# A change to a kernel

A Trainium2 kernel in raw Bass. Each change is traced through the code before it is run; then its result is given, and at the end why.

## The inputs

From the reference program:

~~~python
kernel_name = 'mk_dlrm_tower_d1_rec_r8_6da897'
~~~

The reference program's inputs, by name, type and shape:

~~~text
dense_ctx: float32 [2048, 16]
ids: int32 [2048, 39]
tbl_0: float32 [125000, 16]
tbl_1: float32 [125000, 16]
tbl_2: float32 [1250, 16]
tbl_3: float32 [125000, 16]
tbl_4: float32 [1000, 16]
tbl_5: float32 [1250, 16]
tbl_6: float32 [12500, 16]
tbl_7: float32 [1000, 16]
tbl_8: float32 [1000, 16]
tbl_9: float32 [125000, 16]
tbl_10: float32 [1250, 16]
tbl_11: float32 [1250, 16]
tbl_12: float32 [12500, 16]
tbl_13: float32 [1000, 16]
tbl_14: float32 [12500, 16]
tbl_15: float32 [1000, 16]
tbl_16: float32 [125000, 16]
tbl_17: float32 [125000, 16]
tbl_18: float32 [12500, 16]
tbl_19: float32 [12500, 16]
tbl_20: float32 [125000, 16]
tbl_21: float32 [1000, 16]
tbl_22: float32 [12500, 16]
tbl_23: float32 [12500, 16]
tbl_24: float32 [125000, 16]
tbl_25: float32 [12500, 16]
tbl_26: float32 [12500, 16]
tbl_27: float32 [12500, 16]
tbl_28: float32 [1250, 16]
tbl_29: float32 [12500, 16]
tbl_30: float32 [1000, 16]
tbl_31: float32 [1250, 16]
tbl_32: float32 [12500, 16]
tbl_33: float32 [1250, 16]
tbl_34: float32 [1000, 16]
tbl_35: float32 [12500, 16]
tbl_36: float32 [1000, 16]
tbl_37: float32 [1000, 16]
tbl_38: float32 [125000, 16]
W_top1: float32 [272, 512]
b_top1: float32 [512]
W_top2: float32 [512, 256]
b_top2: float32 [256]
W_top3: float32 [256, 1]
L0_rec_w0: float32 [39, 39, 128]
L0_rec_w1: float32 [39, 64, 128]
L0_rec_w2: float32 [39, 64, 128]
L0_rec_b0: float32 [128]
L0_rec_b1: float32 [128]
L0_rec_b2: float32 [128]
~~~

## The kernel

This version passes the check below. Parts that the changes do not touch are left out, as marked.

~~~python
from contextlib import ExitStack
import concourse.bass as bass
from concourse import mybir
P = 128
B = 2048
F = 39
D = 16
S = 128
HALF = S // 2
BT = B // P
LANES = 4
Q = D // LANES
CHUNK = LANES * P
CHUNKS = BT * Q
PARTS = 3
ROT = 3
ROWS0 = ROT * F
ROTATIONS = list(range(1, (F + 1) // 2)) + [0]
# ... lines 19 to 31 stand in the diff
DENSE = 16
M1 = H1 // P
M2 = H2 // P
NB = 512
VOCAB = [125000, 125000, 1250, 125000, 1000, 1250, 12500, 1000, 1000, 125000, 1250, 1250, 12500, 1000, 12500,
         1000, 125000, 125000, 12500, 12500, 125000, 1000, 12500, 12500, 125000, 12500, 12500, 12500, 1250,
         12500, 1000, 1250, 12500, 1250, 1000, 12500, 1000, 1000, 125000]
ALU = mybir.AluOpType
ACT = mybir.ActivationFunctionType
F32 = mybir.dt.float32
BF16 = mybir.dt.bfloat16
# ... lines 43 to 70 stand in the diff
        def sb(name, shape, dt=F32):
            return ctx.enter_context(nc.sbuf_tensor(name, shape, dt))
        def ps(name, shape, dt=F32):
# ... lines 74 to 80 stand in the diff
        w2_sb = sb("w2_sb", [P, 2 * len(WHOLE2), S])
        w_hi = sb("w_hi", [P, NS, 2, S], F32R)
        w_lo = sb("w_lo", [P, NS, 2, S], F32R)
        cb_sb = sb("cb_sb", [P, 3])
        wt3_sb = sb("wt3_sb", [P, M2])
        bt1_sb = sb("bt1_sb", [P, M1])
        bt2_sb = sb("bt2_sb", [P, M2])
        ids_sb = sb("ids_sb", [P, F], I32)
        emb = sb("emb", [P, F, D])
        parts = sb("parts", [P, D, PARTS * F], BF16)
        x0parts = sb("x0parts", [PARTS * F, CHUNK], BF16)
        x0stack = sb("x0stack", [P, CHUNK])
        x0rep = sb("x0rep", [P, TWICE + I1, 2, CHUNK])
        prod = sb("prod", [P, PRODS, 2, CHUNK])
        hi = sb("hi", [P, SPLITS, 2, CHUNK], F32R)
        lo = sb("lo", [P, SPLITS, 2, CHUNK], F32R)
        direct = sb("direct", [P, 2, 2, CHUNK])
        lanesum = sb("lanesum", [P, 2, CHUNK // 2])
        logit = sb("logit", [P, 2, B])
        ps_sel = ps("ps_sel", [P, 2, CHUNK])
        maps1 = ps("maps1", [P, CHUNK])
        maps2 = ps("maps2", [P, CHUNK])
# ... lines 103 to 121 stand in the diff
        s_mlp_c = sem("s_mlp_c")
        s_mlp_w = sem("s_mlp_w")
        s_store = sem("s_store")
        s_rep = [sem(f"s_rep{j}") for j in range(I1)]
        s_gather = sem("s_gather")
        s_w0 = sem("s_w0")
        s_whi = sem("s_whi")
        s_wlo = sem("s_wlo")
        s_step = sem("s_step")
# ... lines 131 to 136 stand in the diff
        s_hi = sem("s_hi")
        s_lov = sem("s_lov")
        s_log = sem("s_log")
        s_used = sem("s_used")
        s_maps1 = sem("s_maps1")
        s_maps2 = sem("s_maps2")
        s_direct0 = sem("s_direct0")
        s_direct1 = sem("s_direct1")
        s_direct2 = sem("s_direct2")
        s_add = sem("s_add")
        s_sum = sem("s_sum")
        s_h1 = sem("s_h1")
        s_h1r = sem("s_h1r")
        s_h2 = sem("s_h2")
        s_h2r = sem("s_h2r")
        s_y = sem("s_y")
        s_yc = sem("s_yc")
        s_out = sem("s_out")
        CIN_LOADS = 8
# ... lines 156 to 196 stand in the diff
                        sp.dma_start(pair(parity, j)[HALF * i:HALF * (i + 1), :, :],
                                     rows[None, :, :].broadcast_to([HALF, 2, CHUNK])).then_inc(s_rep[j], 16)
            def load_ids(t):
                sp.wait_ge(s_gather, 16 * F * t)
                sp.nop(nofuse=True)
                sp.dma_start(ids_sb[:, :], ids[bass.ds(t, 1), :, :].rearrange("o p f -> (o p) f")) \
                    .then_inc(s_ids, 16)
            def step(t, q):
                replicate(Q * t + q + 1, (q + 1) % 2)
            sp.dma_start(ids_sb[:, :], ids[0]).then_inc(s_ids, 16)
            for dst, src in ((stage, w_split.rearrange("p (k g) m -> p k g m", g=2)),
                             (stage0[:, 0, :, :], w0a), (stage0[:, 1, :, :], w0b),
                             (sel_sb, sel), (ident_sb[:, :], ident), (w1_sb[:, :, :], w1_whole),
                             (w2_sb[:, :, :], w2_whole), (cb_sb[:, :], cin_bias)):
                sp.dma_start(dst, src).then_inc(s_cin_w, 16)
            for dst, src in ((wt3_sb[:, :], wt3), (bt1_sb[:, :], bt1), (bt2_sb[:, :], bt2)):
                sp.dma_start(dst, src).then_inc(s_mlp_c, 16)
            load_ids(1)
            sp.wait_ge(s_wlo, 1)
            replicate(0, 0)
            step(0, 0)
            step(0, 1)
            with sp.Fori(0, BT - 2) as t:
                load_ids(t + 2)
                for q in range(2, Q):
                    step(t, q)
                for q in range(2):
                    step(t + 1, q)
            for q in range(2, Q):
# ... lines 226 to 235 stand in the diff
            sp.dma_start(out.rearrange("b o -> o b"), y_sb).then_inc(s_out, 16)
            sp.wait_ge(s_out, 16)
        @block.gpsimd
        def _(pool):
            def gather(t, fields):
                for f in fields:
                    pool.indirect_dma_start(
                        emb[:, f, :], None, tables[f][:, :],
                        bass.IndirectOffsetOnAxis(ap=ids_sb[:, f:f + 1], axis=0)).then_inc(s_gather, 16)
            def lane_sums(t, q):
                c, half = Q * t + q, CHUNK // 2
                r = direct[:, q % 2, :, :]
                pool.wait_ge(s_direct0, c + 1)
                pool.wait_ge(s_direct1, c + 1)
                pool.wait_ge(s_direct2, c + 1)
                done = ADDS * t + (2 * q - 1 if q else 0)
                wait_past(pool, s_add, done)
                if q == 0:
                    pool.tensor_tensor(lanesum[:, :, :], r[:, :, 0:half], r[:, :, half:], ALU.add) \
                        .then_inc(s_add, 1)
                    pool.wait_ge(s_add, done + 1)
                else:
                    pool.tensor_tensor(lanesum[:, :, :], lanesum[:, :, :], r[:, :, 0:half], ALU.add) \
                        .then_inc(s_add, 1)
                    pool.wait_ge(s_add, done + 1)
                    pool.tensor_tensor(lanesum[:, :, :], lanesum[:, :, :], r[:, :, half:], ALU.add) \
                        .then_inc(s_add, 1)
                    pool.wait_ge(s_add, done + 2)
                pool.sem_inc(s_sum, 1)
# ... lines 265 to 291 stand in the diff
            quarters = [range(F * i // 4, F * (i + 1) // 4) for i in range(4)]
            pool.wait_ge(s_ids, 16)
            gather(0, range(F))
            step(0, 0, 1, range(0, F // 2))
            step(0, 1, 1, range(F // 2, F))
            with pool.Fori(0, BT - 2) as t:
                step(t, 2, t + 2, quarters[0])
                step(t, 3, t + 2, quarters[1])
                step(t + 1, 0, t + 2, quarters[2])
                step(t + 1, 1, t + 2, quarters[3])
            step(BT - 2, 2)
# ... lines 303 to 309 stand in the diff
            def split(t):
                dve.wait_ge(s_gather, 16 * F * (t + 1))
                for i in range(PARTS):
                    part = parts[:, :, F * i:F * (i + 1)].rearrange("p d f -> p f d")
                    if i:
                        dve.wait_ge(s_step, 5 * t + 2 * i)
                    nc.vector.tensor_copy(part, emb[:, :, :]).then_inc(s_step, 1)
                    dve.wait_ge(s_step, 5 * t + 2 * i + 1)
                    if i < PARTS - 1:
# ... lines 319 to 374 stand in the diff
            dve.wait_ge(s_whi, 1)
            nc.vector.tensor_tensor(w_lo[:, :, :, :], stage, w_hi[:, :, :, :].bitcast(F32),
                                    ALU.subtract).then_inc(s_wlo, 1)
            split(0)
# ... lines 379 to 395 stand in the diff
                act.wait_ge(s_xt, n + 1)
# ... lines 397 to 406 stand in the diff
                    nc.scalar.activation(maps[at:at + HALF, :], z[rows:rows + HALF, :], ACT.Relu,
                                         bias=cb_sb[rows:rows + HALF, layer:layer + 1]).then_inc(done, 1)
# ... lines 409 to 459 stand in the diff
                    act.wait_ge(s_h1, M1 * n + m + 1)
                    if m == 0:
                        wait_past(act, s_h2, M2 * n)
                    nc.scalar.activation(hidden[:, m, :], ps_h1[m], ACT.Relu,
                                         bias=bt1_sb[:, m:m + 1]).then_inc(s_h1r, 1)
                for m, z in enumerate((ps_z0, ps_z1)):
                    act.wait_ge(s_h2, M2 * n + m + 1)
                    if m == 0:
                        wait_past(act, s_y, n)
                    nc.scalar.activation(hidden[:, M1 + m, :], z[:, :], ACT.Relu,
                                         bias=bt2_sb[:, m:m + 1]).then_inc(s_h2r, 1)
                act.wait_ge(s_y, n + 1)
                nc.scalar.activation(y_sb[0:1, bass.ds(NB * n, NB)], ps_z2[0:1, :], ACT.Copy).then_inc(s_yc, 1)
            mlp(0)
            with act.Fori(1, B // NB) as n:
                mlp(n)
# ... lines 476 to 560 stand in the diff
            pe.wait_ge(s_direct2, CHUNKS)
            def mlp(n):
                cols = bass.ds(NB * n, NB)
                wait_past(pe, s_h1r, M1 * n)
                for m in range(M1):
                    ms = slice(P * m, P * (m + 1))
                    for k in range(2):
                        nc.tensor.matmul(ps_h1[m], wt1_sb[:, k, ms], logit[:, k, cols], start=k == 0, stop=False)
                    nc.tensor.matmul(ps_h1[m], wt1d_sb[:, ms], dense_sb[:, cols], start=False, stop=True) \
                        .then_inc(s_h1, 1)
                wait_past(pe, s_h2r, M2 * n)
                for m, z in enumerate((ps_z0, ps_z1)):
                    for k in range(M1):
                        pe.wait_ge(s_h1r, M1 * n + k + 1)
                        last = nc.tensor.matmul(z[:, :], wt2_sb[:, k, P * m:P * (m + 1)], hidden[:, k, :],
                                                start=k == 0, stop=k == M1 - 1)
                    last.then_inc(s_h2, 1)
                wait_past(pe, s_yc, n)
                for k in range(M2):
                    pe.wait_ge(s_h2r, M2 * n + k + 1)
                    last = nc.tensor.matmul(ps_z2[0:1, :], wt3_sb[:, k:k + 1], hidden[:, M1 + k, :],
                                            start=k == 0, stop=k == M2 - 1)
                last.then_inc(s_y, 1)
            mlp(0)
            with pe.Fori(1, B // NB) as n:
                mlp(n)
def kernel(**inputs):
    import ml_dtypes
    import numpy as np
    import concourse.bacc as bacc
    from concourse.bass_utils import run_bass_kernel_spmd as run
    f32 = np.float32
    x = {k: np.asarray(v) for k, v in inputs.items()}
    w0 = x["L0_rec_w0"]
    w0a, w0b = np.zeros((P, T0, S), f32), np.zeros((P, T0, S), f32)
    sel = np.zeros((PARTS * F, 2 * I0, P), ml_dtypes.bfloat16)
    h = np.arange(F)
    rows = [part * F for part in range(PARTS)]
    for i in range(ROT):
        for r0 in rows:
            sel[r0 + h, 0, i * F + h] = 1
    for n, r in enumerate(ROTATIONS):
        t, i = divmod(n, ROT)
        k = (h + r) % F
        w0a[i * F + h, t] = w0[h, k]
        if r:
            w0b[i * F + h, t] = w0[k, h]
        for r0 in rows:
            sel[r0 + k, 1 + t, i * F + h] = 1
    def pairs(w):
        full = np.zeros((2 * T1, HALF, S), f32)
        full[:F] = w
        return np.ascontiguousarray(full.reshape(T1, P, S).transpose(1, 0, 2))
    swap = np.r_[HALF:S, 0:HALF]
    w1, w2 = pairs(x["L0_rec_w1"][:, :, swap]), pairs(x["L0_rec_w2"])
    def tiles(w, items):
        return np.ascontiguousarray(w[:, [2 * j + i for j in items for i in range(2)]])
    cin_bias = np.stack([x["L0_rec_b0"], x["L0_rec_b1"][swap], x["L0_rec_b2"]], axis=1)
    wt1 = x["W_top1"][np.r_[swap, S:S + S + DENSE]]
    arrays = {
        "ids": np.ascontiguousarray(x["ids"].reshape(BT, P, F)),
        "dense_t": np.ascontiguousarray(x["dense_ctx"].T),
        "sel": sel,
        "ident": np.eye(P, dtype=ml_dtypes.bfloat16),
        "w0a": w0a,
        "w0b": w0b,
        "w1_whole": tiles(w1, WHOLE1),
        "w2_whole": tiles(w2, WHOLE2),
        "w_split": np.concatenate([tiles(w1, SPLIT1), tiles(w2, SPLIT2)], axis=1),
        "cin_bias": np.ascontiguousarray(cin_bias),
        "wt1": np.ascontiguousarray(wt1),
        "bt1": np.ascontiguousarray(x["b_top1"].reshape(M1, P).T),
        "wt2": x["W_top2"],
        "bt2": np.ascontiguousarray(x["b_top2"].reshape(M2, P).T),
        "wt3": np.ascontiguousarray(x["W_top3"].reshape(M2, P).T),
    }
    tables = {f"tbl_{f}": x[f"tbl_{f}"] for f in range(F)}
    nc = bacc.Bacc("TRN2", target_bir_lowering=False, num_devices=1)
    def dram(name, a):
        return nc.dram_tensor(name, a.shape, mybir.dt.from_np(a.dtype), kind="ExternalInput").ap()
    tbl_aps = [dram(f"tbl_{f}", tables[f"tbl_{f}"]) for f in range(F)]
    aps = {name: dram(name, a) for name, a in arrays.items()}
    out = nc.dram_tensor("out", (B, 1), F32, kind="ExternalOutput").ap()
    x0rows = nc.dram_tensor("x0rows", (2, 2 * T1, CHUNK), F32, kind="Internal").ap()
# ... lines 645 to 648 left out
~~~

## The check

Each version is built for the chip and then run in the instruction-level simulator with its race detector on. The run must end, and the outputs must be finite and agree with the reference within bounds. A version can fail by a data race, a semaphore race, a deadlock, NaN or inf, wrong values, a read of memory that it has not written, or a refusal by the build. The simulator fills memory that was never written with NaN and refuses most reads of bytes that still belong to an earlier tile.

## Change 1, to the kernel above

~~~diff
--- before.py
+++ after.py
@@ -19,13 +19,17 @@
 T0 = -(-len(ROTATIONS) // ROT)
 T1 = (F + 1) // 2
 I0 = (T0 + 1) // 2
+TILES0 = [tuple(range(2 * j, min(2 * j + 2, T0))) for j in range(I0)]
 I1 = T1 // 2
-TWICE = 4
 PRODS = 6
 SPLITS = 6
+X0_PLACE = 4
 SPLIT_PLACE = 7
-SELECT_PLACE = 5
-STACK_PLACE = 9
+STACK_PLACE = 6
+SELECT_STACK_PLACE = 1
+SELECT_AHEAD = 5
+GATHER_PLACE = 0
+SUM_PLACE = 7
 LAG = 3
 H1 = 512
 H2 = 256
@@ -43,28 +47,53 @@
 I32 = mybir.dt.int32
 F32R = mybir.dt.float32r
 WHOLE, V, G = "whole", "V", "G"
-KINDS1 = [G, V, G, WHOLE, V, G, V, G, WHOLE]
-KINDS2 = [G, V, G, V, WHOLE, G, V, G, V]
-LAYER1 = [(1, j, kind) for j, kind in enumerate([WHOLE] + KINDS1)]
+KINDS1 = [G, V, G, WHOLE, G, V, G, V, G, WHOLE]
+KINDS2 = [G, V, G, V, WHOLE, G, V, WHOLE, G, WHOLE]
+HEAD2 = 7
+LAYER1 = [(1, j, kind) for j, kind in enumerate(KINDS1)]
 LAYER0 = [(0, j, WHOLE) for j in range(I0)]
-LAYER2 = [(2, j, kind) for j, kind in enumerate([WHOLE] + KINDS2)]
-ITEMS = LAYER1 + LAYER0 + LAYER2
-LAST_ITEMS = LAYER1 + LAYER2
+LAYER2 = [(2, j, kind) for j, kind in enumerate(KINDS2)]
+HEAD, TAIL = LAYER2[:HEAD2], LAYER2[HEAD2:]
+MIDDLE = [TAIL[0], LAYER0[0], TAIL[1], LAYER0[1], TAIL[2], LAYER0[2], LAYER0[3]]
+ITEMS = LAYER1 + MIDDLE + HEAD
+FIRST_ITEMS = LAYER1 + LAYER0 + HEAD
+LAST_ITEMS = LAYER1 + TAIL + HEAD + TAIL
+TWICE = len(TAIL)
 def count(items, kinds):
     return sum(kind in kinds for _, _, kind in items)
 NI = len(ITEMS)
 NS = count(ITEMS, (V, G))
-NV = count(ITEMS, (V,))
-NG = count(ITEMS, (G,))
-SPLIT_AT = [k for k, (_, _, kind) in enumerate(ITEMS) if kind != WHOLE]
 WHOLE1, WHOLE2 = ([j for _, j, kind in layer if kind == WHOLE] for layer in (LAYER1, LAYER2))
 SPLIT1, SPLIT2 = ([j for _, j, kind in layer if kind != WHOLE] for layer in (LAYER1, LAYER2))
-assert I0 % 2 == 0 and Q % 2 == 0 and NI % PRODS == 0 and NS * Q % SPLITS == 0
+ALL = (WHOLE, V, G)
+assert Q % 2 == 0 and NI % PRODS == 0 and NS * Q % SPLITS == 0 and len(TAIL) == 3
 def wait_past(eng, sem, value):
     if not isinstance(value, int) or value > 0:
         eng.wait_ge(sem, value)
-def first_item(c):
-    return I0 + NI * c
+def before(c, kinds=ALL):
+    start = count(LAYER0, kinds)
+    if isinstance(c, int) and c == 0:
+        return start
+    return start + count(FIRST_ITEMS, kinds) + count(ITEMS, kinds) * (c - 1)
+def items_of(c):
+    if isinstance(c, int):
+        return LAYER0 if c < 0 else FIRST_ITEMS if c == 0 else LAST_ITEMS if c == CHUNKS - 1 else ITEMS
+    return ITEMS
+def upto(c, k, kinds=ALL):
+    own = count(items_of(c)[:k + 1], kinds)
+    return own if isinstance(c, int) and c < 0 else before(c, kinds) + own
+def at(c, layer, j, late=False):
+    where = [k for k, item in enumerate(items_of(c)) if item[:2] == (layer, j)]
+    return where[-1 if late else 0]
+def back(c, k, n, kinds=ALL):
+    while True:
+        for i in range(k - 1, -1, -1):
+            n -= items_of(c)[i][2] in kinds
+            if n == 0:
+                return c, i
+        if isinstance(c, int) and c < 0:
+            return None
+        c, k = c - 1, len(items_of(c - 1))
 def dlrm_tower(nc, tables, ids, dense_t, sel, ident, w0a, w0b, w1_whole, w2_whole, w_split, cin_bias, wt1, bt1, wt2, bt2, wt3,
                x0rows, out):
     with ExitStack() as ctx:
@@ -74,7 +103,8 @@
             return ctx.enter_context(nc.psum_tensor(name, shape, dt))
         def sem(name):
             return ctx.enter_context(nc.semaphore(name))
-        sel_buf = sb("sel_buf", [P, I0 * P])
+        wt2_sb = sb("wt2_sb", [P, M1, H2])
+        sel_buf = sb("sel_buf", [P, (T0 + 1) // 2 * P])
         ident_sb = sb("ident_sb", [P, P], BF16)
         w0_sb = sb("w0_sb", [P, T0, S])
         w1_sb = sb("w1_sb", [P, 2 * len(WHOLE1), S])
@@ -103,19 +133,19 @@
         ps_z0 = ps("ps_z0", [P, CHUNK])
         ps_z1 = ps("ps_z1", [P, CHUNK])
         ps_z2 = ps("ps_z2", [P, CHUNK])
-        ps_xt = ps("ps_xt", [P, CHUNK], BF16)
+        ps_x = ps("ps_x", [P, CHUNK])
         sel_sb = sel_buf[0:PARTS * F, :].bitcast(BF16).rearrange("p (g m) -> p g m", m=P)
         stage0 = prod[:, 0:2, :, :].rearrange("p a b n -> p (a b n)")[:, 0:2 * T0 * S] \
             .rearrange("p (a g m) -> p a g m", a=2, m=S)
         stage = x0rep[:, 0:5, :, :].rearrange("p a b n -> p (a b n)")[:, 0:NS * 2 * S] \
             .rearrange("p (k g m) -> p k g m", g=2, m=S)
-        once = x0rep[:, TWICE:2 * TWICE, :, :].rearrange("p a b n -> p (a b n)")
+        once = x0rep[:, I1 - TWICE:I1, :, :].rearrange("p a b n -> p (a b n)")
         dense_sb = once[0:DENSE, 0:B]
         wt1_sb = once[:, B:B + 2 * H1].rearrange("p (k m) -> p k m", k=2)
-        wt2_sb = once[:, B + 2 * H1:B + 2 * H1 + M1 * H2].rearrange("p (k m) -> p k m", k=M1)
         wt1d_sb = sel_buf[0:DENSE, 0:H1]
-        hidden = x0rep[:, 2 * TWICE:, :, :].rearrange("p a b n -> p (a b) n")
+        hidden = x0rep[:, 0:3, :, :].rearrange("p a b n -> p (a b) n")
         y_sb = direct[0:1, :, :, :].rearrange("p a b n -> p (a b n)")
+        ps_xt = ps_x[:, 0:CHUNK // 2].bitcast(BF16)
         ps_h1 = (ps_sel[:, 0, :], ps_sel[:, 1, :], maps1[:, :], maps2[:, :])
         s_ids = sem("s_ids")
         s_cin_w = sem("s_cin_w")
@@ -131,6 +161,7 @@
         s_split = sem("s_split")
         s_xt = sem("s_xt")
         s_x0 = sem("s_x0")
+        s_sela = sem("s_sela")
         s_sel = sem("s_sel")
         s_stack = sem("s_stack")
         s_prod = sem("s_prod")
@@ -156,41 +187,42 @@
         ADDS = 2 * Q
         block = ctx.enter_context(nc.Block())
         def pair(parity, j):
-            return x0rep[:, j if parity and j < TWICE else TWICE + j, :, :]
-        def wait_lo(eng, kind, c, items, k):
-            if kind == V:
-                eng.wait_ge(s_lov, NV * c + count(items[:k + 1], (V,)))
-            else:
-                eng.wait_ge(s_log, NG * c + count(items[:k + 1], (G,)))
-        def wait_split_free(eng, c, items, k):
-            before = count(items[:k], (V, G)) - SPLITS
-            if before >= 0:
-                at = [i for i, (_, _, kind) in enumerate(items) if kind != WHOLE][before]
-                eng.wait_ge(s_used, first_item(c) + at + 1)
-            elif not isinstance(c, int) or c > 0:
-                eng.wait_ge(s_used, first_item(c - 1) + SPLIT_AT[before + NS] + 1)
-        def split_slot(q, items, k):
-            return (NS * q + count(items[:k], (V, G))) % SPLITS
-        def make_lo(eng, op, c, q, items, k, done):
-            slot = split_slot(q, items, k)
-            eng.wait_ge(s_hi, NS * c + count(items[:k + 1], (V, G)))
-            wait_split_free(eng, c, items, k)
-            op(lo[:, slot, :, :], prod[:, (I0 + k) % PRODS, :, :], hi[:, slot, :, :].bitcast(F32),
+            return x0rep[:, j + (TWICE if parity and j >= HEAD2 else 0), :, :]
+        def wait_lo(eng, c, k):
+            kind = items_of(c)[k][2]
+            eng.wait_ge(s_lov if kind == V else s_log, upto(c, k, (kind,)))
+        def wait_split_free(eng, c, k):
+            past = back(c, k, SPLITS, (V, G))
+            if past:
+                eng.wait_ge(s_used, upto(*past))
+        def prod_slot(c, k):
+            if isinstance(c, int) and c < 0:
+                return k
+            return (before(0 if isinstance(c, int) and c == 0 else 1) + k) % PRODS
+        def split_slot(q, c, k):
+            own = count(items_of(c)[:k], (V, G))
+            return (before(c if isinstance(c, int) and c == 0 else Q + q, (V, G)) + own) % SPLITS
+        def make_lo(eng, op, c, q, k, done):
+            slot = split_slot(q, c, k)
+            eng.wait_ge(s_hi, upto(c, k, (V, G)))
+            wait_split_free(eng, c, k)
+            op(lo[:, slot, :, :], prod[:, prod_slot(c, k), :, :], hi[:, slot, :, :].bitcast(F32),
                ALU.subtract).then_inc(done, 1)
         @block.sync
         def _(sp):
             def replicate(n, parity):
+                c = n - 1
                 sp.wait_ge(s_stack, n + 1)
                 sp.nop(nofuse=True)
                 if not isinstance(n, int) or n > 1:
-                    sp.wait_ge(s_prod, first_item(n - 1))
+                    sp.wait_ge(s_prod, before(c))
                     sp.nop(nofuse=True)
                 sp.dma_start(x0rows[parity], x0stack[0:2 * T1, :]).then_inc(s_store, 16)
                 sp.wait_ge(s_store, 16 * (n + 1))
                 sp.nop(nofuse=True)
-                for j in range(I1):
-                    if not isinstance(n, int) or n > 0:
-                        sp.wait_ge(s_prod, first_item(n - 1) + j + 1 + (0 if j < TWICE else I1 + I0))
+                for j in list(range(HEAD2, I1)) + list(range(HEAD2)):
+                    if (not isinstance(n, int) or n > 0) and (2, j) in [x[:2] for x in items_of(c)]:
+                        sp.wait_ge(s_prod, upto(c, at(c, 2, j)))
                         sp.nop(nofuse=True)
                     for i in range(2):
                         rows = x0rows[parity, 4 * j + i:4 * j + i + 3:2, :]
@@ -226,10 +258,11 @@
                 step(BT - 2, q)
             for q in range(Q - 1):
                 step(BT - 1, q)
-            sp.wait_ge(s_prod, first_item(CHUNKS - 1))
+            end = CHUNKS - 1
+            sp.wait_ge(s_prod, upto(end, at(end, 2, I1 - 1)))
             sp.dma_start(dense_sb, dense_t).then_inc(s_mlp_w, 16)
             sp.dma_start(wt1_sb, wt1[0:2 * P, :].rearrange("(k p) m -> p k m", p=P)).then_inc(s_mlp_w, 16)
-            sp.dma_start(wt2_sb, wt2.rearrange("(k p) m -> p k m", p=P)).then_inc(s_mlp_w, 16)
+            sp.dma_start(wt2_sb[:, :, :], wt2.rearrange("(k p) m -> p k m", p=P)).then_inc(s_mlp_w, 16)
             sp.wait_ge(s_sel, I0 * CHUNKS)
             sp.dma_start(wt1d_sb, wt1[2 * P:, :]).then_inc(s_mlp_w, 16)
             sp.wait_ge(s_yc, B // NB)
@@ -265,27 +298,23 @@
                 if q == Q - 1:
                     pool.tensor_tensor(logit[:, :, bass.ds(P * t, P)], lanesum[:, :, 0:P], lanesum[:, :, P:half],
                                        ALU.add).then_inc(s_add, 1)
-            def step(t, q, tile=None, fields=(), items=ITEMS):
+            def step(t, q, tile=None, fields=()):
                 c = Q * t + q
+                items = items_of(c)
                 mine = [k for k, (_, _, kind) in enumerate(items) if kind == G]
-                late = [k for k in mine if items[k][0] == 2]
+                start, summed = GATHER_PLACE, SUM_PLACE
                 fields = list(fields)
-                for k in mine:
-                    if k == late[0]:
-                        if q:
-                            lane_sums(t, q - 1)
-                        elif not isinstance(t, int) or t > 0:
-                            lane_sums(t - 1, Q - 1)
-                        if fields:
-                            pool.wait_ge(s_ids, 16 * (tile + 1))
-                            pool.nop(nofuse=True)
-                            pool.wait_ge(s_split, tile)
-                            pool.nop(nofuse=True)
-                            gather(tile, fields[:3])
-                            fields = fields[3:]
-                    make_lo(pool, pool.tensor_tensor, c, q, items, k, s_log)
-                    if k in late and fields:
-                        take = -(-len(fields) // (len(late) - late.index(k)))
+                for n, k in enumerate(mine):
+                    if n == summed and (not isinstance(c, int) or c > 0):
+                        lane_sums(*((t, q - 1) if q else (t - 1, Q - 1)))
+                    if n == start and fields:
+                        pool.wait_ge(s_ids, 16 * (tile + 1))
+                        pool.nop(nofuse=True)
+                        pool.wait_ge(s_split, tile)
+                        pool.nop(nofuse=True)
+                    make_lo(pool, pool.tensor_tensor, c, q, k, s_log)
+                    if n >= start and fields:
+                        take = -(-len(fields) // (len(mine) - n))
                         gather(tile, fields[:take])
                         fields = fields[take:]
                 assert not fields
@@ -303,7 +332,7 @@
             step(BT - 2, 3)
             for q in range(Q - 1):
                 step(BT - 1, q)
-            step(BT - 1, Q - 1, items=LAST_ITEMS)
+            step(BT - 1, Q - 1)
             lane_sums(BT - 1, Q - 1)
         @block.vector
         def _(dve):
@@ -319,56 +348,54 @@
                         nc.vector.tensor_tensor(emb[:, :, :], emb[:, :, :], part, ALU.subtract) \
                             .then_inc(s_step, 1)
                 nc.vector.sem_inc(s_split, 1)
-            def wait_prod_free(c, items, k):
-                if k >= PRODS:
-                    c, items, k = c, items, k - PRODS
-                elif isinstance(c, int) and c == 0:
-                    wait_past(dve, s_used, I0 + k - PRODS + 1)
+            def wait_prod_free(c, k):
+                past = back(c, k, PRODS)
+                if past is None:
                     return
+                if items_of(past[0])[past[1]][2] == WHOLE:
+                    dve.wait_ge(s_used, upto(*past))
                 else:
-                    c, items, k = c - 1, ITEMS, NI + k - PRODS
-                kind = items[k][2]
-                if kind == WHOLE:
-                    dve.wait_ge(s_used, first_item(c) + k + 1)
-                else:
-                    wait_lo(dve, kind, c, items, k)
+                    wait_lo(dve, *past)
             def twice(x):
                 return x[:, None, :].broadcast_to([P, 2, CHUNK])
             def rotate(n, j, slot):
                 dve.wait_ge(s_stack, n + 1)
                 dve.wait_ge(s_sel, I0 * n + j + 1)
-                if j == 0:
-                    nc.vector.tensor_tensor(prod[:, slot, 0, :], x0stack[:, :], ps_sel[:, 1, :],
-                                            ALU.mult).then_inc(s_prod, 1)
-                else:
-                    nc.vector.tensor_tensor(prod[:, slot, :, :], twice(x0stack), ps_sel[:, :, :],
-                                            ALU.mult).then_inc(s_prod, 1)
-            def product(c, parity, items, k):
-                layer, j, _ = items[k]
-                slot = (I0 + k) % PRODS
-                wait_prod_free(c, items, k)
+                tiles = len(TILES0[j])
+                nc.vector.tensor_tensor(prod[:, slot, 0:tiles, :], twice(x0stack)[:, 0:tiles, :],
+                                        ps_sel[:, 0:tiles, :], ALU.mult).then_inc(s_prod, 1)
+            def product(c, q, k):
+                layer, j, _ = items_of(c)[k]
+                slot = prod_slot(c, k)
+                wait_prod_free(c, k)
                 if layer == 0:
                     rotate(c + 1, j, slot)
                     return
+                chunk, parity, maps, made = c, q % 2, maps1, s_maps1
+                if layer == 2:
+                    maps, made = maps2, s_maps2
+                    if j >= HEAD2 and k < at(c, 2, 0):
+                        chunk, parity = c - 1, (q + 1) % 2
                 if j == 0:
-                    dve.wait_ge(s_maps1 if layer == 1 else s_maps2, 2 * (c + 1))
-                dve.wait_ge(s_rep[j], 32 * (c + 1))
-                nc.vector.tensor_tensor(prod[:, slot, :, :], pair(parity, j), twice(maps1 if layer == 1 else maps2),
-                                        ALU.mult).then_inc(s_prod, 1)
-            def step(t, q, items=ITEMS, split_next=False):
+                    dve.wait_ge(made, 2 * (c + 1))
+                dve.wait_ge(s_rep[j], 32 * (chunk + 1))
+                nc.vector.tensor_tensor(prod[:, slot, :, :], pair(parity, j), twice(maps), ALU.mult) \
+                    .then_inc(s_prod, 1)
+            def step(t, q, late, split_next=False):
                 c = Q * t + q
-                first = not isinstance(c, int) or c > 0
-                late = [(c - 1, (q - 1) % Q, ITEMS, NI + k) for k in range(-LAG, 0) if first and ITEMS[k][2] == V]
+                items = items_of(c)
                 for k, (layer, j, kind) in enumerate(items):
-                    while late and (late[0][3] <= k - LAG + (NI if late[0][1] != q else 0)
-                                    or (layer, j) == (2, 0)):
-                        make_lo(dve, nc.vector.tensor_tensor, *late.pop(0), s_lov)
-                    product(c, q % 2, items, k)
+                    waits = items is LAST_ITEMS and (layer, j) == (2, 0)
+                    while late and (late[0][3] <= k or waits):
+                        ago, q1, k1, _ = late.pop(0)
+                        make_lo(dve, nc.vector.tensor_tensor, c - ago, q1, k1, s_lov)
+                    product(c, q, k)
                     if kind == V:
-                        late.append((c, q, items, k))
+                        late.append((0, q, k, k + LAG))
                     if k == SPLIT_PLACE and split_next:
                         dve.wait_ge(s_xt, c + 2)
                         split(t + 1)
+                return [(ago + 1, q1, k1, due - len(items)) for ago, q1, k1, due in late]
             dve.wait_ge(s_cin_w, 16 * CIN_LOADS)
             nc.vector.tensor_tensor(w0_sb[:, :, :], stage0[:, 0, :, :], stage0[:, 1, :, :], ALU.add) \
                 .then_inc(s_w0, 1)
@@ -379,17 +406,16 @@
             dve.wait_ge(s_w0, 1)
             for j in range(I0):
                 rotate(0, j, j)
+            late = []
             for q in range(Q):
-                step(0, q, split_next=q == 2)
+                late = step(0, q, late, split_next=q == 2)
             with dve.Fori(1, BT - 1) as t:
                 for q in range(Q):
-                    step(t, q, split_next=q == 2)
-            for q in range(Q - 1):
-                step(BT - 1, q)
-            step(BT - 1, Q - 1, items=LAST_ITEMS)
-            for k in range(len(LAST_ITEMS) - LAG, len(LAST_ITEMS)):
-                if LAST_ITEMS[k][2] == V:
-                    make_lo(dve, nc.vector.tensor_tensor, CHUNKS - 1, Q - 1, LAST_ITEMS, k, s_lov)
+                    late = step(t, q, late, split_next=q == 2)
+            for q in range(Q):
+                late = step(BT - 1, q, late)
+            for _, q, k, _ in late:
+                make_lo(dve, nc.vector.tensor_tensor, CHUNKS - 1, q, k, s_lov)
         @block.scalar
         def _(act):
             def x0_copy(n):
@@ -397,10 +423,10 @@
                 wait_past(act, s_sel, I0 * n)
                 nc.scalar.activation(x0parts[:, :], ps_xt[0:PARTS * F, :], ACT.Copy).then_inc(s_x0, 1)
             def stack_copy(n, made):
-                act.wait_ge(s_sel, I0 * n + 1)
+                act.wait_ge(s_sela, n + 1)
                 wait_past(act, s_prod, made)
                 wait_past(act, s_store, 16 * n)
-                nc.scalar.activation(x0stack[:, :], ps_sel[:, 0, :], ACT.Copy).then_inc(s_stack, 1)
+                nc.scalar.activation(x0stack[:, :], ps_x[:, :], ACT.Copy).then_inc(s_stack, 1)
             def relu_maps(z, layer, rows, maps, contracted, done):
                 act.wait_ge(s_used, contracted)
                 for at in (0, HALF):
@@ -409,51 +435,55 @@
             def relu_direct(z, layer, rows, parity, done):
                 nc.scalar.activation(direct[rows:rows + HALF, parity, 0, :], z[rows:rows + HALF, :], ACT.Relu,
                                      bias=cb_sb[rows:rows + HALF, layer:layer + 1]).then_inc(done, 1)
-            def relu0(n, parity, contracted, summed):
-                relu_maps(ps_z0, 0, 0, maps1, contracted, s_maps1)
-                wait_past(act, s_sum, summed)
-                relu_direct(ps_z0, 0, HALF, parity, s_direct0)
             def relu2(c, parity, contracted):
                 act.wait_ge(s_used, contracted)
                 nc.scalar.activation(direct[:, parity, 1, :], ps_z2[:, :], ACT.Relu,
                                      bias=cb_sb[:, 2:3]).then_inc(s_direct2, 1)
-            def round_hi(c, q, items, k):
-                act.wait_ge(s_prod, first_item(c) + k + 1)
-                wait_split_free(act, c, items, k)
-                nc.scalar.activation(hi[:, split_slot(q, items, k), :, :], prod[:, (I0 + k) % PRODS, :, :],
+            def round_hi(c, q, k):
+                act.wait_ge(s_prod, upto(c, k))
+                wait_split_free(act, c, k)
+                nc.scalar.activation(hi[:, split_slot(q, c, k), :, :], prod[:, prod_slot(c, k), :, :],
                                      ACT.Copy).then_inc(s_hi, 1)
-            def step(t, q, items=ITEMS):
+            def step(t, q):
                 c = Q * t + q
-                more = items is ITEMS
+                items = items_of(c)
+                more, first = items is not LAST_ITEMS, items is FIRST_ITEMS
+                head = at(c, 2, 0)
                 for k, (layer, j, kind) in enumerate(items):
+                    if k == head:
+                        if not first:
+                            act.wait_ge(s_prod, upto(c, at(c, 2, I1 - 1)))
+                        relu_maps(ps_z1, 1, HALF, maps2, upto(c, I1 - 1), s_maps2)
                     if kind != WHOLE:
-                        round_hi(c, q, items, k)
-                    if layer == 1 and j == 3 and (not isinstance(c, int) or c > 0):
-                        relu2(c - 1, (q + 1) % 2, first_item(c))
-                    if layer == 1 and j == 4 and more:
+                        round_hi(c, q, k)
+                    if k == X0_PLACE and more:
                         x0_copy(c + 1)
-                    if layer == 1 and j == STACK_PLACE and more:
-                        stack_copy(c + 1, first_item(c))
-                    if layer == 1 and j == I1 - 1:
-                        relu_maps(ps_z1, 1, HALF, maps2, first_item(c) + I1, s_maps2)
-                    if layer == 2 and j == 2:
+                    if k == STACK_PLACE and more:
+                        stack_copy(c + 1, before(c))
+                    if k == head + 1:
                         relu_direct(ps_z1, 1, 0, q % 2, s_direct1)
-                    if layer == 2 and j == 4 and more:
-                        relu0(c + 1, (q + 1) % 2, first_item(c) + I1 + I0, c)
+                    if k == head + 2 and not first:
+                        relu2(c - 1, (q + 1) % 2, upto(c, at(c, 2, I1 - 1)))
+                    if k == head + 3 and more:
+                        relu_maps(ps_z0, 0, 0, maps1, upto(c, at(c, 0, I0 - 1)), s_maps1)
+                    if k == head + HEAD2 - 1 and more:
+                        wait_past(act, s_sum, c)
+                        relu_direct(ps_z0, 0, HALF, (q + 1) % 2, s_direct0)
             act.wait_ge(s_cin_w, 16 * CIN_LOADS)
             nc.scalar.activation(w_hi[:, :, :, :], stage, ACT.Copy).then_inc(s_whi, 1)
             x0_copy(0)
             stack_copy(0, 0)
-            relu0(0, 0, I0, 0)
+            relu_maps(ps_z0, 0, 0, maps1, I0, s_maps1)
+            relu_direct(ps_z0, 0, HALF, 0, s_direct0)
             for q in range(Q):
                 step(0, q)
             with act.Fori(1, BT - 1) as t:
                 for q in range(Q):
                     step(t, q)
-            for q in range(Q - 1):
+            for q in range(Q):
                 step(BT - 1, q)
-            step(BT - 1, Q - 1, items=LAST_ITEMS)
-            relu2(CHUNKS - 1, 1, first_item(CHUNKS - 1) + len(LAST_ITEMS))
+            end = CHUNKS - 1
+            relu2(end, end % 2, upto(end, len(LAST_ITEMS) - 1))
             act.wait_ge(s_mlp_c, 16 * 3)
             def mlp(n):
                 for m in range(M1):
@@ -476,85 +506,85 @@
         @block.tensor
         def _(pe):
             def transposes(n, q):
-                wait_past(pe, s_x0, n)
+                wait_past(pe, s_stack, n)
                 for d in range(LANES):
                     last = nc.tensor.transpose(ps_xt[0:PARTS * F, P * d:P * (d + 1)],
                                                parts[:, LANES * q + d, :], ident_sb[:, :])
                 last.then_inc(s_xt, 1)
+            def select_stack(n):
+                pe.wait_ge(s_x0, n + 1)
+                nc.tensor.matmul(ps_x[:, :], sel_sb[:, 0, :], x0parts[:, :], start=True, stop=True) \
+                    .then_inc(s_sela, 1)
             def select(n, g, made):
-                if g == 0:
-                    pe.wait_ge(s_x0, n + 1)
-                    wait_past(pe, s_stack, n)
-                if g == 1:
-                    pe.wait_ge(s_stack, n + 1)
                 wait_past(pe, s_prod, made)
-                for i in range(2):
-                    last = nc.tensor.matmul(ps_sel[:, i, :], sel_sb[:, 2 * g + i, :], x0parts[:, :],
+                for i, tile in enumerate(TILES0[g]):
+                    last = nc.tensor.matmul(ps_sel[:, i, :], sel_sb[:, 1 + tile, :], x0parts[:, :],
                                             start=True, stop=True)
                 last.then_inc(s_sel, 1)
             def whole(item, slot, w, tiles, z, first, final):
-                pe.wait_ge(s_prod, item + 1)
+                pe.wait_ge(s_prod, item)
                 for i, tile in enumerate(tiles):
                     last = nc.tensor.matmul(z[:, :], w[:, tile, :], prod[:, slot, i, :],
                                             start=first and i == 0, stop=final and i == len(tiles) - 1)
                 last.then_inc(s_used, 1)
-            def layer0(n, j, item, slot):
+            def contract(c, q, k):
+                layer, j, kind = items_of(c)[k]
+                slot = prod_slot(c, k)
+                z = (ps_z0, ps_z1, ps_z2)[layer]
                 if j == 0:
-                    wait_past(pe, s_direct0, n)
-                whole(item, slot, w0_sb, (0,) if j == 0 else (2 * j - 1, 2 * j), ps_z0, j == 0, j == I0 - 1)
-            def contract(c, q, items, k):
-                layer, j, kind = items[k]
-                item, slot = first_item(c) + k, (I0 + k) % PRODS
+                    wait_past(pe, (s_direct0, s_direct1, s_direct2)[layer], c + 1 if layer == 0 else c)
                 if layer == 0:
-                    layer0(c + 1, j, item, slot)
+                    whole(upto(c, k), slot, w0_sb, TILES0[j], z, j == 0, j == I0 - 1)
                     return
-                z, w = (ps_z1, w1_sb) if layer == 1 else (ps_z2, w2_sb)
-                if j == 0:
-                    wait_past(pe, s_direct1 if layer == 1 else s_direct2, c)
                 if kind == WHOLE:
-                    at = 2 * (WHOLE1 if layer == 1 else WHOLE2).index(j)
-                    whole(item, slot, w, (at, at + 1), z, j == 0, j == I1 - 1)
+                    w, wholes = (w1_sb, WHOLE1) if layer == 1 else (w2_sb, WHOLE2)
+                    tile = 2 * wholes.index(j)
+                    whole(upto(c, k), slot, w, (tile, tile + 1), z, j == 0, j == I1 - 1)
                     return
-                at = split_slot(q, items, k)
+                buf = split_slot(q, c, k)
                 row = SPLIT1.index(j) if layer == 1 else len(SPLIT1) + SPLIT2.index(j)
-                pe.wait_ge(s_hi, NS * c + count(items[:k + 1], (V, G)))
+                pe.wait_ge(s_hi, upto(c, k, (V, G)))
                 for i in range(2):
                     for w in (w_lo, w_hi):
-                        nc.tensor.matmul(z[:, :], w[:, row, i, :], hi[:, at, i, :], start=False, stop=False)
-                wait_lo(pe, kind, c, items, k)
+                        nc.tensor.matmul(z[:, :], w[:, row, i, :], hi[:, buf, i, :],
+                                         start=j == 0 and i == 0 and w is w_lo, stop=False)
+                wait_lo(pe, c, k)
                 for i in range(2):
-                    last = nc.tensor.matmul(z[:, :], w_hi[:, row, i, :], lo[:, at, i, :],
+                    last = nc.tensor.matmul(z[:, :], w_hi[:, row, i, :], lo[:, buf, i, :],
                                             start=False, stop=j == I1 - 1 and i == 1)
                 last.then_inc(s_used, 1)
-            def step(t, q, items=ITEMS):
+            def step(t, q):
                 c = Q * t + q
-                more = items is ITEMS
+                items = items_of(c)
+                more = items is not LAST_ITEMS
                 if more:
                     if q == Q - 1:
                         pe.wait_ge(s_split, t + 2)
                     transposes(c + 1, (q + 1) % Q)
                 for k in range(len(items)):
-                    g = k - SELECT_PLACE
-                    if more and 0 <= g < I0:
-                        select(c + 1, g, first_item(c) if g == 0 else first_item(c) + I1 + g)
-                    contract(c, q, items, k)
+                    if more and k == SELECT_STACK_PLACE:
+                        select_stack(c + 1)
+                    for g in range(I0 if more else 0):
+                        if k == at(c, 0, g) - SELECT_AHEAD:
+                            select(c + 1, g, upto(c, at(c, 0, g - 1)) if g else before(c))
+                    contract(c, q, k)
             pe.wait_ge(s_cin_w, 16 * CIN_LOADS)
             pe.wait_ge(s_split, 1)
             transposes(0, 0)
+            select_stack(0)
             for g in range(I0):
                 select(0, g, g)
             pe.wait_ge(s_w0, 1)
-            for j in range(I0):
-                layer0(0, j, j, j)
+            for k in range(I0):
+                contract(-1, 0, k)
             pe.wait_ge(s_wlo, 1)
             for q in range(Q):
                 step(0, q)
             with pe.Fori(1, BT - 1) as t:
                 for q in range(Q):
                     step(t, q)
-            for q in range(Q - 1):
+            for q in range(Q):
                 step(BT - 1, q)
-            step(BT - 1, Q - 1, items=LAST_ITEMS)
             pe.wait_ge(s_mlp_c, 16 * 3)
             pe.wait_ge(s_mlp_w, 16 * 4)
             pe.wait_ge(s_add, ADDS * BT)
~~~

### Trace

1. The hunks in order.
- Constants: `TWICE` becomes `len(TAIL)`; new place constants.
- Item lists: `ITEMS`, `FIRST_ITEMS`, `LAST_ITEMS`, with `before`, `upto`, `at`, `back`.
- Buffers: `wt2_sb` becomes its own tensor; `ps_xt` becomes a bf16 view of the new bank `ps_x`; `once` and `hidden` move inside `x0rep`; `s_sela` is new.
- SP: `pair`, slot helpers and `replicate` are rewritten, with waits on `s_prod`, increments of `s_store` and `s_rep[j]`, and a new j order; the end-of-kernel loads get new waits.
- Pool: gathers and lane sums move.
- DVE: products, late `lo` work and `rotate`.
- ACT: the order of copies and relus.
- PE: `select_stack` is new; layer 2's last three items run in the next chunk.

2. Numbers. ROTATIONS has 20 entries, so T0=7, T1=20, I0=4, I1=10 and TILES0 is (0,1),(2,3),(4,5),(6). LAYER1 has 10 items, HEAD 7, TAIL j=7,8,9. ITEMS is 24, FIRST_ITEMS 21, LAST_ITEMS 23. Splits are 8+7=15 per ITEMS and 14 in FIRST. The asserts hold: 24%6=0, 60%6=0, len(TAIL)=3. `before(0)`=4, `before(1)`=25, `before(2)`=49. Product slots start at 4 in chunk 0 and at 1 in every later chunk. Split slots: before(c)=14+15(c-1), and four chunks add 60, so `before(Q + q)` modulo 6 fits every loop trip. The slot arithmetic agrees.

3. Space. `wt2_sb` adds 4·256·4=4096 bytes per partition. `x0rep` goes from 14 to 13 pairs of 4096 bytes. `w1_sb` loses one WHOLE item and `w2_sb` gains one. The net is zero. `once` has 3072 floats: 2048 for `dense_sb` and 1024 for `wt1_sb`. `hidden` has six rows, M1+M2=6. PSUM uses 2+1+1+3+1=8 banks.

4. Does the shared bank `ps_x` collide? `transposes(n)` waits `wait_past(pe, s_stack, n)`, `x0_copy` waits `s_xt`, `select_stack` waits `s_x0 >= n + 1`, `stack_copy` waits `s_sela >= n + 1`. The four accesses form a chain, so PE and ACT never meet in the bank.

5. Can PE stall on a select ahead of its own contraction? In ITEMS layer 0 stands at k=11,13,15,16, so selects fall at k=6,8,10,11. The select at 11 waits for product 15, whose slot is freed by item 9 (WHOLE), contracted before k=11. The select at 10 waits for product 13, freed by `lo` of item 7. In FIRST the selects are at 5..8; the last waits for product 12, freed by `lo` of item 6. `stack_copy` at ACT k=6 needs `select_stack` at PE k=1, which needs `x0_copy` at ACT k=4; for their slots, products 0..4 of chunk 0 need only layer-0 contractions of chunk -1. No cycle appears.

6. Are the maps and direct buffers safe? At head, ACT waits `upto(c, at(c, 2, I1 - 1))`, so the deferred tail has finished reading `maps2`. `relu2(c-1)` at head+2 waits for the tail's contraction, and PE's next (2,0) waits `s_direct2 >= c`. Pool's sum stands before mine[7], which is k=19=head+2; ACT reaches `relu2` without that item's `lo`. `relu_direct` for layer 0 waits `s_sum >= c`, covering the old parity. These hold.

7. `x0rep` bytes. `pair` puts j<7 at j, even-parity tail at 7..9 and odd-parity tail at 10..12. For n>=2, replicate(n) waits for the tail product in chunk n-1, which is chunk n-2's, the last reader of that parity. For n=1 the odd slots 10..12 have no reader yet, so no data hazard exists there. Memory alone does not settle it, because the semaphore is also shared.

8. Can two rounds of increments on `s_rep[7]` overlap? The SP order is now `list(range(HEAD2, I1)) + list(range(HEAD2))`, and the guard is `(2, j) in [x[:2] for x in items_of(c)]`. For n=1, c=0 and `items_of(0)` is FIRST_ITEMS, which holds layer 2 only for j=0..6. So j=7,8,9 of replicate(1) are issued with no `s_prod` wait. The old code waited there for the layer-1 product of chunk 0, `first_item(n - 1) + j + 1`.

9. What else gates replicate(1)? `sp.wait_ge(s_stack, 2)`; the `n > 1` wait is skipped; then `s_store >= 32`, which covers only the stores to `x0rows`. `stack_copy(1)` runs on ACT at k=6 of chunk 0, after `round_hi(0, 0, 6)`, which waits `s_prod >= upto(0, 6)`=11. That proves products (1,0) to (1,6), hence the waits on `s_rep[0..6]`. Its other waits are `s_sela >= 2`, `s_prod >= 4` and `s_store >= 16`. PE's `select_stack(1)` stands before k=1. None of them passes through `s_rep[7]`, `s_rep[8]` or `s_rep[9]`.

10. The consumer is DVE's product (1,7) of chunk 0: `dve.wait_ge(s_rep[j], 32 * (chunk + 1))`, that is 32, meant for the two DMAs of replicate(0). It comes after product (1,6), with nothing ordering it before SP's next round. Two more DMAs of 16 each can be in flight on `s_rep[7]` at that wait. One early and one later DMA, or partial counts of several, can make 32. Does the one SP queue order them? The Trainium skill's DMA page says completion is not FIFO per issuing engine, and that two in-flight DMAs sharing a semaphore can satisfy a wait before the first has landed. So replicate(0) being issued first does not close this. The same applies to j=8 and j=9.

11. Later rounds: replicate(2) at j=7 waits `upto(1, 10)`, after chunk 1's (1,7) to (1,9), which waited for 64. From there each round is serialized; j<7 waits for (2,j). The hole is only at n=1. `x0rows[0]` is rewritten at n=2 after `before(1)`=25 products, which include all of chunk 0's replica waits.

12. The end: `dense_sb` loads wait for chunk 63's deferred tail j=9, the last reader of slots 7..9; chunk 63 itself uses 10..12. `hidden` covers slots 0..2, read last by HEAD, before the final tail. These close.

13. Weighing: buffers, slots and progress hold. The fault is the unguarded second round on `s_rep[7..9]` in chunk 0. On a usual schedule the first round lands in time and the values stay right, but the wait can be met by different increments, and a detector that follows orderings should report it whatever the timing. The forecast is a semaphore race; a data race on the replica read would be its consequence.

Verdict before the run: it fails with a semaphore race (chance of passing: 14 in 100).

### Result

The version deadlocked.

~~~text
DeadlockException: Deadlock detected!
simulate(): machine quiescent with 42 timeline(s) still parked — deadlock:
  core 0 I-1065: parked on SemWait { wait: SyncWait { sync_type: semaphore, id: 120, ant_name: Some("s_split"), wait_mode: sem_ge_reg, wait_value: None, wait_reg: Some("Pool_tmp_1062") }, receive_overhead_ns: 8 }
  core 0 I-200: parked on SemWait { wait: SyncWait { sync_type: semaphore, id: 125, ant_name: Some("s_stack"), wait_mode: sem_ge_reg, wait_value: None, wait_reg: Some("SP_tmp_197") }, receive_overhead_ns: 0 }
  core 0 I-2011: parked on SemWait { wait: SyncWait { sync_type: semaphore, id: 129, ant_name: Some("s_log"), wait_mode: sem_ge_imm, wait_value: Some(18), wait_reg: None }, receive_overhead_ns: 11 }
  core 0 I-3540: parked on SemWait { wait: SyncWait { sync_type: semaphore, id: 126, ant_name: Some("s_prod"), wait_mode: sem_ge_imm, wait_value: Some(56), wait_reg: None }, receive_overhead_ns: 4 }
  core 0 I-4792: parked on SemWait { wait: SyncWait { sync_type: semaphore, id: 129, ant_name: Some("s_log"), wait_mode: sem_ge_imm, wait_value: Some(18), wait_reg: None }, receive_overhead_ns: 29 }
[cut]
~~~

## Trying a fix

The trace missed this cycle, which stands in chunk 2; the message is cut. `before(2, (G,))` is 8+9=17, so `s_log >= 18` is item 0's `lo`: DVE needs it for product 6, PE for contraction 0. Pool has not made it: with `GATHER_PLACE = 0` it first waits `s_split >= 2` (t=0, tile 2). DVE raises that in `split(1)`, after product 7. `s_prod` stops at 49+6=55 under ACT's 56; SP waits for the later `stack_copy`. The changed gather place set it off. The wait must stay, since it protects `emb`, but stand after the `lo` DVE needs. Place 4 is item 8, whose product follows the split anyway. All gather steps share the constant. Separately, step 10's gap at `s_rep[7..9]` is closed by restoring chunk 0's layer-1 wait.

~~~diff
--- before.py
+++ after.py
@@ -29,5 +29,5 @@
 SELECT_STACK_PLACE = 1
 SELECT_AHEAD = 5
-GATHER_PLACE = 0
+GATHER_PLACE = 4
 SUM_PLACE = 7
 LAG = 3
@@ -222,6 +222,7 @@
                 sp.nop(nofuse=True)
                 for j in list(range(HEAD2, I1)) + list(range(HEAD2)):
-                    if (not isinstance(n, int) or n > 0) and (2, j) in [x[:2] for x in items_of(c)]:
-                        sp.wait_ge(s_prod, upto(c, at(c, 2, j)))
+                    if not isinstance(n, int) or n > 0:
+                        layer = 2 if (2, j) in [x[:2] for x in items_of(c)] else 1
+                        sp.wait_ge(s_prod, upto(c, at(c, layer, j)))
                         sp.nop(nofuse=True)
                     for i in range(2):
~~~

Pool now makes `lo` of items 0, 2, 4 and 6 before the split wait, so products 6 and 7 and `split(t + 1)` can run. Five G items remain in ITEMS and four in FIRST_ITEMS, enough to issue every field. The added SP waits need only chunk 0's layer-1 products, which read replicate(0). No memory total changes. The remaining risk is a later race or order fault that the early deadlock hid. Chance of passing: 83 in 100.

The patched version passed the check.

The pass confirms that the cycle is gone; the patched version was not run on a chip. Place 4 appears to cure it, delaying gathers also in chunks without a split. The `replicate` hunk, not tested alone, only adds order, delaying the first odd-slot fills. "restoring chunk 0's layer-1 wait" is false: for j≥4 the old line added `I1 + I0`, a layer-2 product. "step 10's gap" is none; the hindsight shows why.

## Why change 1 failed

The rule is the code's own wait graph: Pool issues in order, so every `lo` behind a gather gate waits for that gate, and a gate must not precede a `lo` on the way to its own increment. In the starting kernel the gate stood at `late[0]`, the first layer-2 G item, after all layer-1 `lo` work. A chip would hang too.

The trace in hindsight. No step visited Pool's gather gate. Step 1 noted only that "gathers and lane sums move"; step 5 wrote "No cycle appears" after tracing PE, ACT and the products, taking it that Pool would deliver each `lo`. Putting `GATHER_PLACE = 0` beside `SPLIT_PLACE = 7` and `PRODS = 6` would have shown the loop. Step 13's "progress hold" is false for the same reason.

Step 8 reads the new guard rightly but not the old one: with `TWICE = 4`, the old wait for j=7..9 added `I1 + I0`, so it was for a layer-2 product. Step 9's chain is right, but the race that step 10 draws is false, and so are step 11's "The hole is only at n=1" and the fault named in step 13. The new order issues j=7..9 before j=0..6, and `s_prod` at 11 proves `s_rep[0..6]` full before replicate(1). The replica DMAs have an outer size of 64, so likely 16 engines each, and the Trainium skill's DMA page says that an engine's semaphore write lands only after its earlier writes. With those engine counts the first round on j=7..9 is over before the second is issued. Step 10 took "not FIFO" without the page's case of differing engine counts. The patched version adds a wait there, so its pass does not test this point.

To carry over. When a wait is moved ahead of an engine's work in a ring of slots, find where its increment is issued and count whether that engine can get there with the slots still unfreed: here product 6 of a six-slot ring came before the split after product 7.
